# A change to a kernel

A Trainium2 kernel in raw Bass. Each change is traced through the code before it is run; then its result is given, and at the end why.

## The inputs

From the reference program:

~~~python
kernel_name = 'mk_decoder_preln_d1_seqx_r4_a886c4'
~~~

The reference program's inputs, by name, type and shape:

~~~text
x: float32 [4, 1024, 256]
ctx_1024: float32 [4, 77, 256]
L0_attn_WQ: float32 [256, 256]
L0_attn_WK: float32 [256, 256]
L0_attn_WO: float32 [256, 256]
L0_attn_Winv: float32 [256, 256]
L0_attn_U_b: float32 [256, 64]
L0_attn_V_b: float32 [256, 64]
L0_attn_W_b: float32 [256, 64]
L0_attn_bias_b: float32 [256]
L0_attn_U_t: float32 [256, 64]
L0_attn_V_t: float32 [256, 64]
L0_attn_W_t: float32 [256, 64]
L0_attn_X_t: float32 [256, 64]
L0_attn_bias_t: float32 [256]
L0_attn_alpha_bi: float32 []
L0_attn_alpha_tri: float32 []
L0_xattn_q_w: float32 [256, 256]
L0_xattn_k_w: float32 [256, 256]
L0_xattn_norm_w: float32 [256]
L0_xattn_gate_w: float32 [256, 256]
L0_xattn_gate_b: float32 [256]
L0_ffn_w_gate: float32 [704, 256]
L0_ffn_w_up: float32 [704, 256]
L0_ffn_w_down: float32 [256, 704]
~~~

## The kernel

This version passes the check below. Parts that the changes do not touch are left out, as marked.

~~~python
from contextlib import ExitStack
import concourse.bass as bass
from concourse import mybir
F32 = mybir.dt.float32
F32R = mybir.dt.float32r
BF16 = mybir.dt.bfloat16
I32 = mybir.dt.int32
ALU = mybir.AluOpType
ACT = mybir.ActivationFunctionType
AX = mybir.AxisListType
P = 128
LN_EPS = 1e-5
# ... lines 13 to 21 left out
GRID_FLOOR = 1.3 * 2.0 ** 22
MASKED = -1.0e30
# ... lines 24 to 30 stand in the diff
    C = ctx_in.shape[1]
    R = U_b.shape[1]
    I = w_gate.shape[0]
    KD = D // P
    TPB = S // P
    NT = B * TPB
    HALF = TPB // 2
    HTOK = HALF * P
    KI = -(-I // P)
    ILAST = I - (KI - 1) * P
    CHUNKS = [(lo, min(2 * P, I - lo)) for lo in range(0, I, 2 * P)]
# ... lines 42 to 45 left out
    PAD = C % 2
    OWN = PAD + C
    SCALE = float(D) ** -0.5
    assert D == 2 * P and HTOK == 512 and R == 64 and C <= P and NCH == 3 and I % QBLOCK == 0
    chunks = [[list(range(c, min(c + 4, i + 2))) for c in range(0, i + 2, 4)] for i in range(TPB)]
    chunk0 = [sum(len(c) for c in chunks[:i]) for i in range(TPB + 1)]
# ... lines 52 to 57 stand in the diff
            return ctx.enter_context(nc.sbuf_tensor(name, shape, dt))
        def sem(name):
            return ctx.enter_context(nc.semaphore(name))
        ident = sb("ident", [P, P])
# ... lines 62 to 66 left out
        inv_row = sb("inv_row", [P, S])
# ... lines 68 to 71 left out
        wq, wk, wo, winv, qw, kw, gw, woT, att_wT = (early[:, k, :].rearrange("p (j n) -> p j n", j=KD) for k in range(9))
        att_w = wq
        bb = sb("bb", [P, KD])
        bt = sb("bt", [P, KD])
# ... lines 76 to 79 left out
        ctx_rows = sb("ctx_rows", [C, B, D])
        out_w = sb("out_w", [P, D])
        bias_row = sb("bias_row", [P, D])
        ctx_keys = sb("ctx_keys", [P, KD, B * C])
        X = sb("X", [P, NT, D])
# ... lines 85 to 91 left out
        scan_rest = xn_sums[:, HALF * D + HTOK:HALF * D + 2 * HTOK]
        fwd_tri = sb("fwd_tri", [P, HTOK])
        inv_z = sb("inv_z", [P, HTOK])
# ... lines 95 to 97 left out
        sm = sb("sm", [P, 11, TPB])
        nrm = sb("nrm", [P, TPB, D])
        nT_h, nT_l = (sb(n, [P, KD, S], F32R) for n in ("nT_h", "nT_l"))
        keys_h, keys_l = (sb(n, [P, KD, OWN + S], F32R) for n in ("keys_h", "keys_l"))
# ... lines 102 to 122 left out
        wg_r = raw[:, 0:KI * D].rearrange("p (a n) -> p a n", a=KI)
        wu_r = raw[:, KI * D:2 * KI * D].rearrange("p (a n) -> p a n", a=KI)
# ... lines 125 to 145 left out
        xnT_h, xnT_l, proj_h, proj_l, att_h, att_l = rooms(parts, HTOK, HTOK, 7 * R, 7 * R, D, D)
        gwT_h, gwT_l = rooms(xq_parts, D, D)
        xn1 = hid[:, HALF:TPB, :]
        xnT1_h, xnT1_l = (t[:, :, :].rearrange("p k n -> p (k n)")[:, 0:KD * HTOK].rearrange("p (k n) -> p k n", k=KD)
                          for t in (keys_h, keys_l))
        FIRST_NT_BANK = (2, 3)
        prob_flat = prob[:, :, :].rearrange("p a n -> p (a n)")
        rkq, ub2, ut, xt, ctxT = rooms(prob_flat, 6 * R, 2 * R, R, R, B * C)
        rkq_g = rkq.rearrange("p k (g n) -> p k g n", g=2)
        def is_first(b):
            return isinstance(b, int) and b == 0
        def over(t, *shape):
            size, f = 1, t
            for n_ in shape:
                size *= n_
            if len(t.shape) == 3:
                f = t[:, :, :].rearrange("p a n -> p (a n)")
            elif len(t.shape) == 4:
# ... lines 164 to 191 left out
        ps = ctx.enter_context(nc.psum_tensor("ps", [P, 8, 512], F32))
# ... lines 193 to 197 left out
        w_in = [sem(f"w_in{k}") for k in range(6)]
# ... lines 199 to 202 left out
        prep_mm, prep_ev, prep_v = sem("prep_products"), sem("prep_copies"), sem("prep_vector")
        s_prep_chain = sem("prep_chain")
        s_inv_count = sem("inv_count")
        s_inv_spread = sem("inv_spread")
        s_inv_row = sem("inv_row")
# ... lines 208 to 217 left out
        s_proj_used = sem("proj_used")
# ... lines 219 to 224 stand in the diff
        s_stats2 = sem("stats2")
        s_mean_var2 = sem("mean_var2")
        s_factor_steps = sem("factor_steps")
        s_factors = sem("factors")
        s_hid_factors = sem("hid_factors")
        s_nrm = sem("nrm")
# ... lines 231 to 237 left out
        s_nT_l = sem("nT_l")
        s_keys_made = sem("keys_made")
        s_keys_h = sem("keys_h")
        s_keys_l = sem("keys_l")
# ... lines 242 to 261 left out
        s_pad_cleared = sem("pad_cleared")
# ... lines 263 to 315 left out
        def _(sp):
            def load(k, *pairs):
                for dst, src in pairs:
                    sp.dma_start(dst, src, allow_slow_non_contiguous=len(src.shape) == 2 and src.shape[1] <= KD).then_inc(w_in[k], 16)
            def load_x(b, halves=range(2)):
                for h in halves:
                    t = slice(h * HALF, (h + 1) * HALF)
# ... lines 323 to 331 stand in the diff
            load(3, (qw, rows(q_w)), (kw, rows(k_w)), (gw, rows(gate_w)),
                 (norm_col[:], norm_w.rearrange("(j p) -> p j", p=P)),
                 (norm_row[:], norm_w.rearrange("(a n) -> a n", a=1).broadcast_to([P, D])),
                 (gate_row[:], gate_b.rearrange("(a n) -> a n", a=1).broadcast_to([P, D])))
# ... lines 336 to 339 left out
            sp.wait_ge(s_pad_cleared, 1)
# ... lines 341 to 344 left out
            with sp.Fori(0, NT) as n:
                sp.wait_ge(s_out_ready, START + n + 1)
                sp.dma_start(out_v[n], X[:, n, :]).then_inc(s_stored, 16)
            sp.wait_ge(s_stored, 16 * NT)
        @block.gpsimd
        def _(pool):
# ... lines 351 to 374 left out
            def rstd_half(q, h):
                c = slice(h * HALF, (h + 1) * HALF)
                pool.wait_ge(s_mean_var1, q + 1)
                if not isinstance(q, int) or q >= 2:
                    pool.wait_ge(s_xn, q - 1)
                g.tensor_tensor(rstd1[:, c], mv[:, c, 1], powers[:, 0, 0:HALF], ALU.add).then_inc(s_var_eps1, 1)
                pool.wait_ge(s_var_eps1, q + 1)
                g.tensor_tensor(rstd1[:, c], rstd1[:, c], powers[:, 2, 0:HALF], ALU.pow)
                g.tensor_tensor(shift1[:, c], mv[:, c, 0], powers[:, 3, 0:HALF], ALU.mult).then_inc(s_neg_mean1, 1)
                pool.wait_ge(s_neg_mean1, q + 1)
                g.tensor_tensor(shift1[:, c], shift1[:, c], rstd1[:, c], ALU.mult).then_inc(s_rstd1, 1)
# ... lines 386 to 411 left out
            def values_half(b, h):
                q = b * 2 + h
                pool.wait_ge(s_nrm, q + 1)
                pool.wait_ge(s_pv, START + b * TPB)
                for i in range(h * HALF, (h + 1) * HALF):
                    last = g.tensor_tensor(V[:, i, :], nrm[:, i, :], norm_row[:], ALU.mult)
                last.then_inc(s_V, 1)
            def sum_half(b, h):
                q = b * 2 + h
                pool.wait_ge(s_hid, q + 1)
                for i in range(h * HALF, (h + 1) * HALF):
                    last = g.tensor_tensor(X[:, b * TPB + i, :], X[:, b * TPB + i, :], hid[:, i, :], ALU.add)
                last.then_inc(s_sum, 1)
# ... lines 425 to 463 left out
            def rstd3_part(part):
                c = NORM_PARTS[part]
                pool.wait_ge(s_mean_var3, (c.stop + TPB - 1) // TPB)
                g.tensor_tensor(rstd3[:, 0, c], mv3[:, c, 1], powers[:, 0, c], ALU.add).then_inc(s_rstd3, 1)
# ... lines 468 to 476 stand in the diff
                sum_half(b, 1)
                if not more:
# ... lines 479 to 499 left out
            def round_x(m):
# ... lines 501 to 509 left out
                g.tensor_tensor(room.rearrange("p (b k) -> p b k", k=QBLOCK), xy.rearrange("p (b k) -> p b k", k=QBLOCK),
# ... lines 511 to 526 stand in the diff
            def round_h(n):
# ... lines 528 to 533 left out
            def add_down(n):
                wait_apart(8, s_down_copied, START + n + 1)
                g.tensor_tensor(X[:, n, :], X[:, n, :], down_out, ALU.add).then_inc(s_out_ready, 1)
# ... lines 537 to 540 left out
            pool.wait_ge(s_pv, START + B * TPB)
# ... lines 542 to 564 left out
        def _(act):
# ... lines 566 to 568 left out
            def xnT_half(q, h):
                for j in range(2):
                    act.wait_ge(s_xn_turned, q * 2 + (j + 1))
                    act.wait_ge(s_proj, q * 4)
                    a.activation(xnT_h[:, :, j * 2 * P:(j + 1) * 2 * P],
                                 ps[:, 6 + j, :].rearrange("p (k n) -> p k n", k=KD), ACT.Copy).then_inc(s_xnT_h, 1)
            def nT_pair(b, j, banks=NT_BANK):
                act.wait_ge(s_nrm_turned, START + b * 4 + (j + 1))
                a.activation(nT_h[:, :, j * 2 * P:(j + 1) * 2 * P],
                             ps[:, banks[j], :].rearrange("p (k n) -> p k n", k=KD), ACT.Copy).then_inc(s_nT_h, 1)
            def keys_half(b, h):
                for m in range(KD):
                    act.wait_ge(s_keys_made, b * 4 + (h * 2 + m + 1))
                    a.activation(keys_h[:, m, OWN + h * HTOK:OWN + (h + 1) * HTOK], ps[:, KEYS_BANK[h] + m, :],
                                 ACT.Copy).then_inc(s_keys_h, 1)
            def ctx_keys_batch(b):
                act.wait_ge(s_nrm_turned, START + b * 4 + 1)
                carry()
                a.activation(keys_h[:, :, PAD:OWN], ctx_keys[:, :, bass.ds(b * C, C)], ACT.Copy).then_inc(s_ctx_keys_h, 1)
            carried = [0]
            def carry():
                k = carried[0]
                a.activation(act_carrier[:, k:k + 1], powers[:, 0, 0:1], ACT.Copy)
                carried[0] += 1
            def xn_half(b, q, h):
                act.wait_ge(s_rstd1, q + 1)
                act.wait_ge(s_xn_turned, q * 2)
                carry()
                for i in range(h * HALF, (h + 1) * HALF):
# ... lines 598 to 603 stand in the diff
                if not (isinstance(b, int) and b == 0):
# ... lines 605 to 614 stand in the diff
                if not (isinstance(b, int) and b == 0):
                    act.wait_ge(s_base, HALF + (b - 1) * TPB + (h + 1) * HALF)
                carry()
                for i in range(h * HALF, (h + 1) * HALF):
                    last = a.activation(hid[:, i, :], X[:, b * TPB + i, :], ACT.Identity, bias=sm[:, 9, i:i + 1],
                                        scale=sm[:, 1, i:i + 1])
                last.then_inc(s_hid, 1)
            def gate_tile(b, i):
                act.wait_ge(s_gz, b * TPB + (i + 1))
                act.wait_ge(s_base, b * TPB + (i + 1))
                a.activation(th[:, i % HALF, :], gz[:, i % 2, :], ACT.Tanh, scale=0.5).then_inc(s_tanh, 1)
                act.wait_ge(s_tanh, b * TPB + (i + 1))
                a.activation(th[:, i % HALF, :], th[:, i % HALF, :], ACT.Identity, bias=half[:, 0:1],
                             scale=0.5).then_inc(s_th, 1)
            def exp_tile(b, i):
# ... lines 630 to 633 left out
                L = (i + 2) * P
                a.activation(prob[:, i % 2, CTX0:L], flat[:, CTX0:L], ACT.Exp, bias=nbias[:, i:i + 1],
                             scale=1.0, accum_out=rsum[:, i:i + 1]).then_inc(s_exp, 1)
            def turn_tile(b, i):
# ... lines 638 to 673 left out
            def x_high(m, u, bank=4):
                act.wait_ge(s_xq_turned, m + 1)
                a.activation(xq_h[:, u, :, :], ps[:, bank, 0:KD * P].rearrange("p (k n) -> p k n", k=KD),
                             ACT.Copy).then_inc(s_xq_h, 1)
            def silu(n, c, first=False):
                lo, width = CHUNKS[c]
# ... lines 680 to 682 left out
                a.activation(sg[:, lo:lo + width], ps[:, c, 0:width], ACT.Silu).then_inc(s_silu, 1)
            def x_magnitude(m):
                act.wait_ge(s_xy, m + 1)
                a.activation(xsq, xy, ACT.Square, scale=GRID_SLOPE).then_inc(s_xsq, 1)
                act.wait_ge(s_xsq, m + 1)
                a.activation(xm, xsq, ACT.Identity, bias=mag_floor[:, 0:1]).then_inc(s_xmag, 1)
            def h_magnitude(n, first=False):
# ... lines 690 to 692 left out
                a.activation(hsq, hy, ACT.Square, scale=GRID_SLOPE).then_inc(s_hsq, 1)
                act.wait_ge(s_hsq, n + 1)
# ... lines 695 to 702 stand in the diff
                        xnT_half(b * 2 + (2 + i // 5), i // 5)
                    if i == (1 if is_first(b) else 0):
                        nT_pair(b, 2)
                        nT_pair(b, 3)
                    if not more and i == 2:
                        w_high(0)
# ... lines 709 to 722 stand in the diff
                            hid_half(b + 1, 0)
                        if i == TPB:
                            nT_pair(b + 1, 0)
# ... lines 726 to 729 left out
                    else:
# ... lines 731 to 745 left out
                        if i == TPB:
                            wd_copy(0)
# ... lines 748 to 754 stand in the diff
            for m in range(KD):
# ... lines 756 to 804 stand in the diff
            batch(B - 1, False)
            def down_turn(n, u):
                act.wait_ge(s_hq_turned, n + 1)
                act.wait_ge(s_down, START + n - 1)
                a.activation(hqT_h[u], flat[:, 5 * 512:5 * 512 + KI * P], ACT.Copy).then_inc(s_hqT, 1)
            def hq_twice(n):
                act.wait_ge(s_hq, n + 1)
                a.activation(hq_wide[:, I:KI * P], hq_wide[:, I - ILAST:I], ACT.Copy).then_inc(s_hq_twice, 1)
            def down_copy(n):
                act.wait_ge(s_down, START + n + 1)
                act.wait_ge(s_out_ready, START + n)
                a.activation(down_out, ps[:, 7, 0:D], ACT.Copy).then_inc(s_down_copied, 1)
# ... lines 817 to 870 left out
        def _(pe):
            mm = nc.tensor.matmul
            turn = nc.tensor.transpose
            def mm_parts(o, weights, moving, start, stop, **kw):
                (wh, wl), (mh, ml) = weights, moving
                mm(o, wh, mh, start=start, stop=False, **kw)
                mm(o, wh, ml, start=False, stop=False, **kw)
                return mm(o, wl, mh, start=False, stop=stop, **kw)
# ... lines 879 to 887 left out
            def spread_inv_count():
                pe.wait_ge(s_inv_count, 1)
                for h in range(2):
# ... lines 891 to 894 left out
                    last.then_inc(s_inv_spread, 1)
            def make_proj_w():
                pe.wait_ge(w_in[1], 16 * 5)
                pe.wait_ge(prep_v, 1)
                for m in range(KD):
                    c = slice(m * P, (m + 1) * P)
                    for g, w_ in enumerate((wk, wq)):
                        for k in range(KD):
                            last = mm(ps[:, m, g * 3 * R:(g + 1) * 3 * R], w_[:, k, c], rkq_g[:, k, g, :],
                                      start=(k == 0), stop=(k == KD - 1))
                last.then_inc(prep_mm, 1)
            def turn_weight(bank, w_):
                for j in range(KD):
# ... lines 908 to 923 stand in the diff
                                  start=(k == 0), stop=(k == KD - 1))
# ... lines 925 to 941 stand in the diff
                pe.wait_ge(s_xn, q + 1)
                if bank == 6 and h:
                    pe.wait_ge(s_x1, b * TPB + HALF)
                elif bank != 6:
                    pe.wait_ge(prep_v, 2)
                elif not isinstance(q, int) or q:
                    pe.wait_ge(s_keys_l, q * 2)
# ... lines 949 to 954 left out
            def proj_tiles(q, ts, banks=(6, 7, 6, 7), xT=(xnT_h, xnT_l)):
# ... lines 956 to 966 left out
            def y_half(b, h):
                pe.wait_ge(s_tri, b * 2 + (h + 1))
                if h == 0:
                    pe.wait_ge(s_proj_used, b * 8 + 4)
                else:
                    pe.wait_ge(s_proj_used, b * 8 + 8)
                for i in range(h * HALF, (h + 1) * HALF):
                    c = slice(i * P, (i + 1) * P)
                    o = ps[:, 6 + i % HALF // 2, (i % 2) * D:(i % 2 + 1) * D]
                    mm(o, ranks[:, c], out_w[:], start=True, stop=True).then_inc(s_y, 1)
            def turn_nrm(b, j, banks=NT_BANK):
                pe.wait_ge(s_nrm, b * 2 + (j // 2 + 1))
# ... lines 979 to 985 left out
            def keys_products(b, h):
                pe.wait_ge(s_nT_l, b * 4 + (h * 2 + 2))
                t = slice(h * HTOK, (h + 1) * HTOK)
                for m in range(KD):
                    c = slice(m * P, (m + 1) * P)
                    for k in range(KD):
                        last = mm_parts(ps[:, KEYS_BANK[h] + m, :], (att_h[:, k, c], att_l[:, k, c]),
                                        (nT_h[:, k, t], nT_l[:, k, t]), start=(k == 0), stop=(k == KD - 1))
                    last.then_inc(s_keys_made, 1)
            def gate_tile(b, i):
                if i >= 2 and i % 2 == 0:
                    pe.wait_ge(s_gz, b * TPB + i)
                c = slice(i * P, (i + 1) * P)
                for k in range(KD):
                    last = mm_parts(ps[:, 2, (i % 2) * D:(i % 2 + 1) * D], (nT_h[:, k, c], nT_l[:, k, c]),
                                    (gwT_h[:, k, :], gwT_l[:, k, :]), start=(k == 0), stop=(k == KD - 1))
                last.then_inc(s_gate, 1)
            def logits_tile(b, i):
                if i == 0:
                    pe.wait_ge(s_keys_l, b * 4 + 2)
# ... lines 1006 to 1008 left out
                if i == HALF:
                    pe.wait_ge(s_keys_l, b * 4 + 4)
# ... lines 1011 to 1013 left out
                L = (i + 2) * P
                for lo in [v for v in (CTX0 - PAD, 512, 1024) if v < L]:
                    hi = min(L, (lo // 512 + 1) * 512)
# ... lines 1017 to 1025 left out
            def turn_tile(b, i, which=(0, 1, 2)):
# ... lines 1027 to 1079 left out
            def x_turn(m, bank=4):
# ... lines 1081 to 1084 left out
                elif fixed and m == 2:
                    pe.wait_ge(s_probT, START + B * CPB)
# ... lines 1087 to 1092 left out
            def gate_up(n, u, c, first=False):
# ... lines 1094 to 1096 left out
                lo, width = CHUNKS[c]
                cols = slice(2 * lo, 2 * (lo + width))
                for k in range(KD):
                    last = mm_parts(ps[:, c, 0:2 * width], (xq_h[:, u, k, :], xq_l[:, u, k, :]),
                                    (wgu_h[:, k, cols], wgu_l[:, k, cols]), start=(k == 0), stop=(k == KD - 1))
# ... lines 1102 to 1109 stand in the diff
                        turn_tile(b, TPB - 1, (0, 1))
                        pe.wait_ge(s_w_h, 2 * KD)
                        pe.wait_ge(s_w_l, 2 * KD)
                        gate_up(0, 0, 0, first=True)
# ... lines 1114 to 1120 stand in the diff
                            proj_tiles(b * 2 + 2, (2, 3))
                        if i == 7:
                            proj_tiles(b * 2 + 3, (2, 3))
                        if i == TPB:
                            turn_nrm(b + 1, 0)
                            turn_nrm(b + 1, 1)
                            y_half(b + 1, 1)
                    if i == 0:
# ... lines 1129 to 1141 stand in the diff
                    if not more and i == 6:
                        x_turn(0, 6)
                        x_turn(1, 7)
                    if not more and i == TPB + 1:
                        gate_up(0, 0, 1, first=True)
                        gate_up(0, 0, 2, first=True)
                        turn_wd(2)
# ... lines 1149 to 1154 stand in the diff
                        if i == 3:
                            proj_tiles(b * 2 + 2, (0, 1))
# ... lines 1157 to 1163 left out
            def keep_warm(count, bank=1):
                for _ in range(count):
                    mm(ps[:, bank, :].rearrange("p (a n) -> p a n", n=P), ident16[:], ident16[:].unsqueeze(1).broadcast_to([P, 4, P]),
                       start=True, stop=True)
            pe.wait_ge(s_ident16, 1)
# ... lines 1169 to 1204 stand in the diff
            batch(B - 1, False)
            def h_turn(n, first=False):
                pe.wait_ge(s_hq_twice, n + 1)
                if first:
                    pe.wait_ge(s_w_l, 2 * KD + 1)
                    pe.wait_ge(s_mix1, START + B * TPB)
# ... lines 1211 to 1266 left out
        def _(ve):
# ... lines 1268 to 1275 left out
            def norm1_half(b, q, h):
# ... lines 1277 to 1287 left out
            def low(o, whole, high):
                return v.tensor_tensor(o, whole, high.bitcast(F32), ALU.subtract)
            def xnT_low(q):
                for j in range(2):
                    c = slice(j * 2 * P, (j + 1) * 2 * P)
                    ve.wait_ge(s_xnT_h, q * 2 + (j + 1))
                    low(xnT_l[:, :, c], ps[:, 6 + j, :].rearrange("p (k n) -> p k n", k=KD),
                        xnT_h[:, :, c]).then_inc(s_xnT_l, 1)
            def nT_low(b, pairs, banks=NT_BANK):
                for j in pairs:
                    c = slice(j * 2 * P, (j + 1) * 2 * P)
                    ve.wait_ge(s_nT_h, b * 4 + (j + 1))
                    low(nT_l[:, :, c], ps[:, banks[j], :].rearrange("p (k n) -> p k n", k=KD),
                        nT_h[:, :, c]).then_inc(s_nT_l, 1)
            def keys_low(b, h):
                c = slice(OWN + h * HTOK, OWN + (h + 1) * HTOK)
                for m in range(KD):
                    ve.wait_ge(s_keys_h, b * 4 + (h * 2 + m + 1))
                    low(keys_l[:, m, c], ps[:, KEYS_BANK[h] + m, :], keys_h[:, m, c]).then_inc(s_keys_l, 1)
            def ctx_keys_low(b):
                ve.wait_ge(s_ctx_keys_h, b + 1)
                low(keys_l[:, :, PAD:OWN], ctx_keys[:, :, bass.ds(b * C, C)], keys_h[:, :, PAD:OWN]).then_inc(s_ctx_keys_l, 1)
            def scan(q, h, o, bank, k):
                ve.wait_ge(s_proj, q * 4 + k)
                start = o[:, HTOK - 1:HTOK] if h else 0.0
                v.tensor_tensor_scan(o[:, :], ones[:].broadcast_to([P, HTOK]), ps[:, bank, :], start, ALU.mult,
                                     ALU.add).then_inc(s_proj_used, 1)
            def bi_half(b, q, h, bank=6):
                scan(q, h, scan_keys, bank, 1)
                ve.wait_ge(s_proj, q * 4 + 2)
                ve.wait_ge(s_proj_used, q * 4 + 1)
                v.tensor_tensor(fwd_tri[:], scan_keys[:], ps[:, bank + 1, :], ALU.mult).then_inc(s_proj_used, 1)
# ... lines 1320 to 1336 stand in the diff
                    n = b * TPB + i
# ... lines 1338 to 1347 stand in the diff
                last.then_inc(s_mean_var2, 1)
            def gate_tile(b, i):
                ve.wait_ge(s_gate, b * TPB + (i // 2 * 2 + 2))
                ve.wait_ge(s_factor_steps, b * 14 + (i // HALF + 1) * 7)
                if i >= 2:
                    ve.wait_ge(s_tanh, b * TPB + (i - 1))
                v.scalar_tensor_tensor(gz[:, i % 2, :], ps[:, 2, (i % 2) * D:(i % 2 + 1) * D], sm[:, 6, i:i + 1], gate_row[:],
                                       ALU.mult, ALU.add).then_inc(s_gz, 1)
            def max_tile(b, i):
                n = b * TPB + i
                ve.wait_ge(s_logits, n + 1)
                v.tensor_reduce(nbias[:, i:i + 1], flat[:, CTX0:(i + 2) * P], AX.X, ALU.max, negate=True).then_inc(s_neg_max, 1)
# ... lines 1360 to 1476 left out
            def step(n, u, done=4, left=3):
# ... lines 1478 to 1497 left out
                if done >= 1:
# ... lines 1499 to 1505 stand in the diff
                            tri_half(b + 1, b * 2 + 2, 0)
                        if i == 5:
                            x1_half(b + 1, 0)
                        if i == 7:
                            tri_half(b + 1, b * 2 + 3, 1)
                        if i == TPB:
                            nT_low(b + 1, (0, 1))
                            x1_half(b + 1, 1)
# ... lines 1514 to 1526 stand in the diff
                            bi_half(b + 1, b * 2 + 3, 1)
# ... lines 1528 to 1533 left out
                    if not more and i == TPB:
                        ve.wait_ge(s_probT, START + B * CPB)
# ... lines 1536 to 1563 left out
            ve.wait_ge(prep_mm, 1)
            inner = ps[:, 0, 0:2 * P].rearrange("p (j n) -> p j n", j=KD)
            v.tensor_copy(rkq[:, :, 5 * R:6 * R], inner[:, :, 0:R])
            v.tensor_copy(rkq[:, :, 2 * R:3 * R], inner[:, :, R:2 * R]).then_inc(prep_v, 1)
# ... lines 1568 to 1599 stand in the diff
            tri_half(0, 1, 1, 4)
# ... lines 1601 to 1616 stand in the diff
            batch(B - 2, True)
            batch(B - 1, False)
            def last_sum(n, bank=7):
                ve.wait_ge(s_down, START + n + 1)
                v.tensor_tensor(X[:, n, :], ps[:, bank, 0:D], X[:, n, :], ALU.add).then_inc(s_out_ready, 1)
# ... lines 1622 to 1710 left out
~~~

## The check

Each version is built for the chip and then run in the instruction-level simulator with its race detector on. The run must end, and the outputs must be finite and agree with the reference within bounds. A version can fail by a data race, a semaphore race, a deadlock, NaN or inf, wrong values, a read of memory that it has not written, or a refusal by the build. The simulator fills memory that was never written with NaN and refuses most reads of bytes that still belong to an earlier tile.

## Change 1, to the kernel above

~~~diff
--- before.py
+++ after.py
@@ -24,7 +24,8 @@
 START = 1
 RAW_PIECES = 5
 WARM_UP = (12, 7)
-FIRST_WARM = 5
+FIRST_WARM = 3
+FIRST_LOGITS = (2, 3)
 def decoder_layer(nc, x, ctx_in, WQ, WK, WO, Winv, U_b, V_b, W_b, bias_b, U_t, V_t, W_t, X_t, bias_t,
                   alpha_bi, alpha_tri, q_w, k_w, norm_w, gate_w, gate_b, w_gate, w_up, w_down, out):
     B, S, D = x.shape
@@ -52,6 +53,7 @@
     CPB = chunk0[TPB]
     NT_BANK = (0, 1, 6, 7)
     KEYS_BANK = (1, 6)
+    FIRST_GATES = [[], [], [], [], [4, 5], [], [6, 7], [], [], []]
     GATES = [[0, 1], [2, 3], [], [], [4, 5], [], [6, 7], [], [], []]
     with ExitStack() as ctx:
         def sb(name, shape, dt=F32):
@@ -219,6 +221,8 @@
         s_zE = sem("zE")
         s_tri = sem("tri")
         s_biased = sem("biased_input")
+        s_bias_made = sem("bias_made")
+        s_bias_row = sem("bias_row")
         s_att_w = sem("attention_weights")
         s_y = sem("y")
         s_x1 = sem("x1")
@@ -323,9 +327,9 @@
                     sp.dma_start(X[:, b * TPB + t.start:b * TPB + t.stop, :], x_v[b][:, t, :]).then_inc(x_in[h], 16)
             load_x(0, (0,))
             load(0, (winv, rows(Winv)), (rkq[:, :, 0:R], rows(W_b)), (rkq[:, :, 3 * R:4 * R], rows(V_b)))
-            load_x(0, (1,))
             load(1, (wq, rows(WQ)), (wk, rows(WK)), (rkq[:, :, 4 * R:5 * R], rows(V_t)), (rkq[:, :, R:2 * R], rows(W_t)),
                  (xt[:], rows(X_t)))
+            load_x(0, (1,))
             load(2, (wo, rows(WO)), (ub2[:, :, 0:R], rows(U_b)), (ut[:], rows(U_t)),
                  (bb[:], bias_b.rearrange("(j p) -> p j", p=P)), (bt[:], bias_t.rearrange("(j p) -> p j", p=P)),
                  (alphas[:, 0:1], alpha_bi.broadcast_to([P, 1])), (alphas[:, 1:2], alpha_tri.broadcast_to([P, 1])))
@@ -468,9 +472,12 @@
                 pool.wait_ge(s_rstd3, 2 * part + 1)
                 g.tensor_tensor(rstd3[:, 0, c], rstd3[:, 0, c], powers[:, 2, c], ALU.pow).then_inc(s_rstd3, 1)
             def batch(b, more, ahead=False):
-                sum_half(b, 0)
+                if not is_first(b):
+                    sum_half(b, 0)
                 values_half(b, 1)
                 base_tiles(b, (0, 1))
+                if is_first(b):
+                    rstd_half(3, 1)
                 base_tiles(b, (2, 3))
                 if more:
                     bias_half(b + 1, 0)
@@ -511,16 +518,17 @@
                                 xs[:, 1, :].unsqueeze(2).broadcast_to([P, XB, QBLOCK]), ALU.mult).then_inc(s_xq, 1)
             rstd_half(0, 0)
             rstd_half(1, 1)
-            pool.wait_ge(prep_ev, 3)
+            pool.wait_ge(s_bias_row, 1)
             bias_half(0, 0)
             bias_half(0, 1)
             factors_half(0, 0)
+            pool.wait_ge(w_in[3], 16 * 6)
+            pool.wait_ge(s_tri, 2)
+            values_half(0, 0)
+            sum_half(0, 0)
             factors_half(0, 1)
             rstd_half(2, 0)
-            rstd_half(3, 1)
-            pool.wait_ge(w_in[3], 16 * 6)
-            values_half(0, 0)
-            with pool.Fori(0, B - 2) as b:
+            for b in range(B - 2):
                 batch(b, True, ahead=True)
             batch(B - 2, True)
             batch(B - 1, False)
@@ -598,6 +606,14 @@
                     last = a.activation(xn[:, i % HALF, :], X[:, b * TPB + i, :], ACT.Identity,
                                         bias=shift1[:, i:i + 1], scale=rstd1[:, i:i + 1])
                 last.then_inc(s_xn, 1)
+            def norm2_tiles(b, lo, hi):
+                if is_first(b) and lo == HALF:
+                    act.wait_ge(s_factors, 2)
+                    carry()
+                for i in range(lo, hi):
+                    last = a.activation(nrm[:, i, :], X[:, b * TPB + i, :], ACT.Identity, bias=sm[:, 10, i:i + 1],
+                                        scale=sm[:, 7, i:i + 1])
+                return last
             def norm2_half(b, h):
                 q = b * 2 + h
                 act.wait_ge(s_factors, q + 1)
@@ -605,10 +621,7 @@
                     act.wait_ge(s_nrm_turned, START + q * 2 - 2)
                     act.wait_ge(s_V, START + q - 1)
                 carry()
-                for i in range(h * HALF, (h + 1) * HALF):
-                    last = a.activation(nrm[:, i, :], X[:, b * TPB + i, :], ACT.Identity, bias=sm[:, 10, i:i + 1],
-                                        scale=sm[:, 7, i:i + 1])
-                last.then_inc(s_nrm, 1)
+                norm2_tiles(b, h * HALF, (h + 1) * HALF).then_inc(s_nrm, 1)
             def hid_half(b, h):
                 q = b * 2 + h
                 act.wait_ge(s_hid_factors, q + 1)
@@ -695,8 +708,16 @@
                 a.activation(hm, hsq, ACT.Identity, bias=mag_floor[:, 0:1]).then_inc(s_hmag, 1)
             def batch(b, more, ahead=False):
                 for i in range(TPB + 2):
+                    if is_first(b) and i == 1:
+                        norm2_tiles(b, HALF, HALF + 2)
                     if i < TPB:
                         exp_tile(b, i)
+                    if is_first(b) and i == 0:
+                        gate_tile(b, 0)
+                    if is_first(b) and i == 1:
+                        norm2_tiles(b, HALF + 2, TPB).then_inc(s_nrm, 1)
+                    if is_first(b) and i == 2:
+                        gate_tile(b, 1)
                     if 1 <= i <= TPB:
                         turn_tile(b, i - 1)
                     if more and i in (2, 5):
@@ -709,14 +730,19 @@
                     if not more and i == 6:
                         x_high(0, 0, 6)
                         x_high(1, 1, 7)
-                    for t in GATES[i]:
+                    for t in FIRST_GATES[i] if is_first(b) else GATES[i]:
                         gate_tile(b, t)
-                    if i == 1:
+                    if i == 1 and not is_first(b):
                         keys_half(b, 1)
                     if i == (3 if more else 2):
                         hid_half(b, 1)
                     if more:
-                        if i in (1, 4):
+                        if is_first(b) and i == 2:
+                            xn_half(b + 1, 2, 0)
+                            keys_half(b, 1)
+                            gate_tile(b, 2)
+                            gate_tile(b, 3)
+                        if i in (1, 4) and not (is_first(b) and i == 1):
                             xn_half(b + 1, b * 2 + (2 + i // 4), i // 4)
                         if i == 6:
                             norm2_half(b + 1, 0)
@@ -748,7 +774,6 @@
                             wd_copy(1)
                             silu(0, 0, first=True)
             xn_half(0, 0, 0)
-            xnT_half(0, 0)
             act.wait_ge(w_in[1], 16 * 5)
             a.activation(proj_h[:, :, 5 * R:6 * R], xt[:], ACT.Copy)
             act.wait_ge(prep_mm, 2)
@@ -756,49 +781,50 @@
                 a.activation(pairs_of(proj_h[:, m, 0:4 * R]), bilinear_sums(m), ACT.Copy)
                 last = a.activation(pairs_of(proj_h[:, m, 3 * R:7 * R])[:, :, R:2 * R], trilinear_sums(m), ACT.Copy)
             last.then_inc(prep_ev, 1)
+            xnT_half(0, 0)
+            for h in range(2):
+                act.wait_ge(s_inv_spread, h + 1)
+                a.activation(inv_row[R:2 * R, h * HTOK:(h + 1) * HTOK], ps[R:2 * R, 4 + h, :], ACT.Copy).then_inc(s_inv_row, 1)
+            act.wait_ge(prep_mm, 3)
+            a.activation(woT, ps[:, 2, :].rearrange("p (j n) -> p j n", j=KD), ACT.Copy).then_inc(prep_ev, 1)
             act.wait_ge(s_rstd1, 2)
             carry()
             for i in range(HALF):
                 last = a.activation(xn1[:, i, :], X[:, HALF + i, :], ACT.Identity,
                                     bias=shift1[:, HALF + i:HALF + i + 1], scale=rstd1[:, HALF + i:HALF + i + 1])
             last.then_inc(s_xn, 1)
-            for h in range(2):
-                act.wait_ge(s_inv_spread, h + 1)
-                a.activation(inv_row[R:2 * R, h * HTOK:(h + 1) * HTOK], ps[R:2 * R, 4 + h, :], ACT.Copy).then_inc(s_inv_row, 1)
-            act.wait_ge(prep_mm, 3)
-            a.activation(woT, ps[:, 2, :].rearrange("p (j n) -> p j n", j=KD), ACT.Copy).then_inc(prep_ev, 1)
+            act.wait_ge(s_bias_made, 1)
+            a.activation(bias_row[:], ps[:, 3, 0:D], ACT.Copy).then_inc(s_bias_row, 1)
+            act.wait_ge(prep_mm, 4)
+            a.activation(out_w[:], ps[:, 2, 0:D], ACT.Copy).then_inc(prep_ev, 1)
             for j in range(2):
                 act.wait_ge(s_xn_turned, 2 + (j + 1))
                 a.activation(xnT1_h[:, :, j * 2 * P:(j + 1) * 2 * P],
                              ps[:, j, :].rearrange("p (k n) -> p k n", k=KD), ACT.Copy).then_inc(s_xnT_h, 1)
-            act.wait_ge(prep_mm, 4)
-            a.activation(out_w[:], ps[:, 2, 0:D], ACT.Copy)
-            a.activation(bias_row[:], ps[:, 2, D:2 * D], ACT.Copy).then_inc(prep_ev, 1)
             act.wait_ge(prep_mm, 5)
             for k in range(KD):
-                last = a.activation(ctxT[:, k, :], ps[:, 6 + k, 0:B * C], ACT.Copy)
+                last = a.activation(ctxT[:, k, :], ps[:, 4 + k, 0:B * C], ACT.Copy)
             last.then_inc(prep_ev, 1)
+            act.wait_ge(prep_mm, 6)
+            a.activation(gwT_h, ps[:, 2, :].rearrange("p (j n) -> p j n", j=KD), ACT.Copy).then_inc(prep_ev, 1)
             act.wait_ge(prep_v, 5)
             for m in range(KD):
                 a.activation(att_w[:, m, :], att_wT[:, m, :], ACT.Copy, scale=norm_col[:, m:m + 1])
                 last = a.activation(att_h[:, m, :], att_wT[:, m, :], ACT.Copy, scale=norm_col[:, m:m + 1])
             last.then_inc(s_att_w, 1)
-            act.wait_ge(prep_mm, 7)
-            a.activation(gwT_h, ps[:, 2, :].rearrange("p (j n) -> p j n", j=KD), ACT.Copy).then_inc(prep_ev, 1)
             norm2_half(0, 0)
+            nT_pair(0, 0, FIRST_NT_BANK)
+            nT_pair(0, 1, FIRST_NT_BANK)
             act.wait_ge(prep_mm, 8)
             for m in range(KD):
-                last = a.activation(ctx_keys[:, m, :], ps[:, 6 + m, 0:B * C], ACT.Copy)
+                last = a.activation(ctx_keys[:, m, :], ps[:, m, 0:B * C], ACT.Copy)
             last.then_inc(prep_ev, 1)
-            nT_pair(0, 0, FIRST_NT_BANK)
-            nT_pair(0, 1, FIRST_NT_BANK)
             act.wait_ge(prep_ev, 6)
             if PAD:
                 a.activation(keys_h[:, :, 0:PAD], ctx_keys[:, :, 0:PAD], ACT.Copy)
             a.activation(keys_h[:, :, PAD:OWN], ctx_keys[:, :, 0:C], ACT.Copy).then_inc(s_ctx_keys_h, 1)
             hid_half(0, 0)
             keys_half(0, 0)
-            norm2_half(0, 1)
             for b in range(B - 2):
                 batch(b, True, ahead=True)
             batch(B - 2, True)
@@ -908,16 +934,19 @@
                     for i in range(KD):
                         last = turn(ps[:, bank, j * D + i * P:j * D + (i + 1) * P], w_[:, i, j * P:(j + 1) * P], ident[:])
                 last.then_inc(prep_mm, 1)
-            def make_out_w():
+            def make_bias_row():
                 pe.wait_ge(prep_v, 3)
                 pe.wait_ge(prep_ev, 2)
                 for k in range(KD):
-                    mm(ps[:, 2, 0:D], ub2[:, k, :], woT[:, k, :], start=(k == 0), stop=(k == KD - 1))
+                    last = mm(ps[:, 3, 0:D], bt[:, k:k + 1].broadcast_to([P, P]), woT[:, k, :], start=(k == 0), stop=(k == KD - 1))
+                last.then_inc(s_bias_made, 1)
+            def make_out_w():
                 for k in range(KD):
-                    last = mm(ps[:, 2, D:2 * D], bt[:, k:k + 1].broadcast_to([P, P]), woT[:, k, :], start=(k == 0), stop=(k == KD - 1))
+                    last = mm(ps[:, 2, 0:D], ub2[:, k, :], woT[:, k, :], start=(k == 0), stop=(k == KD - 1))
                 last.then_inc(prep_mm, 1)
             def make_att_w():
                 pe.wait_ge(w_in[3], 16 * 6)
+                pe.wait_ge(s_bias_row, 1)
                 for m in range(KD):
                     for k in range(KD):
                         last = mm(ps[:, 3, m * D:(m + 1) * D], kw[:, k, m * P:(m + 1) * P], qw[:, k, :],
@@ -925,17 +954,17 @@
                 last.then_inc(prep_mm, 1)
             def turn_ctx():
                 pe.wait_ge(w_in[4], 16)
-                pe.wait_ge(s_proj_used, 2)
+                pe.wait_ge(s_proj_used, 4)
                 for k in range(KD):
                     for b in range(B):
-                        last = turn(ps[:, 6 + k, b * C:(b + 1) * C], ctx_rows[:, b, k * P:(k + 1) * P], ident[0:C, 0:C])
+                        last = turn(ps[:, 4 + k, b * C:(b + 1) * C], ctx_rows[:, b, k * P:(k + 1) * P], ident[0:C, 0:C])
                 last.then_inc(prep_mm, 1)
             def make_ctx_keys():
                 pe.wait_ge(prep_v, 5)
-                pe.wait_ge(s_x1, HALF)
+                pe.wait_ge(s_proj_used, 6)
                 for m in range(KD):
                     for k in range(KD):
-                        last = mm(ps[:, 6 + m, 0:B * C], att_wT[:, k, m * P:(m + 1) * P], ctxT[:, k, :],
+                        last = mm(ps[:, m, 0:B * C], att_wT[:, k, m * P:(m + 1) * P], ctxT[:, k, :],
                                   start=(k == 0), stop=(k == KD - 1))
                 last.then_inc(prep_mm, 1)
             def turn_xn(b, q, h, source=xn, bank=6):
@@ -1102,8 +1131,10 @@
                 last.then_inc(s_gate_up, 1)
             def batch(b, more, ahead=False):
                 for i in range(TPB + 2):
-                    if i < TPB:
+                    if i < TPB and not (is_first(b) and i in FIRST_LOGITS):
                         logits_tile(b, i)
+                    if is_first(b) and i == 0:
+                        keep_warm(FIRST_WARM, 4)
                     if more and i == 5:
                         y_half(b + 1, 0)
                     if not more and i == TPB:
@@ -1114,7 +1145,7 @@
                         turn_tile(b, TPB - 1, (2,))
                         turn_wd(0)
                         turn_wd(1)
-                    elif 1 <= i <= TPB:
+                    elif 1 <= i <= TPB and not (is_first(b) and i == 2):
                         turn_tile(b, i - 1)
                     if more:
                         if i == 4:
@@ -1129,13 +1160,15 @@
                         if not is_first(b):
                             turn_nrm(b, 2)
                             turn_nrm(b, 3)
+                    if not (i == 0 and is_first(b)):
+                        for t in GATES[i]:
+                            gate_tile(b, t)
                     if i == 1 and is_first(b):
-                        keep_warm(3, 5)
+                        logits_tile(b, 2)
+                        turn_tile(b, 1)
                         turn_nrm(b, 2)
                         turn_nrm(b, 3)
-                    for t in GATES[i]:
-                        gate_tile(b, t)
-                    if i == 1:
+                    if i == 1 and not is_first(b):
                         keys_products(b, 1)
                     if more and i == 6:
                         proj_tiles(b * 2 + 3, (0, 1))
@@ -1149,6 +1182,9 @@
                         x_turn(2)
                     if i >= 2:
                         pv_tile(b, i - 2)
+                    if i == 2 and is_first(b):
+                        keys_products(b, 1)
+                        logits_tile(b, 3)
                     if more:
                         if i == 2:
                             turn_xn(b + 1, b * 2 + 2, 0)
@@ -1169,36 +1205,37 @@
             keep_warm(WARM_UP[0])
             make_inner()
             keep_warm(WARM_UP[1])
+            make_proj_w()
             pe.wait_ge(s_const, 1)
             turn_xn(0, 0, 0)
-            make_proj_w()
             spread_inv_count()
             pe.wait_ge(w_in[2], 16 * 7)
             turn_weight(2, wo)
             pe.wait_ge(prep_v, 2)
             proj_tiles(0, (0, 1), (6, 7, 4, 5))
-            turn_xn(0, 1, 1, xn1, 0)
             pe.wait_ge(s_inv_row, 2)
             proj_tiles(0, (2, 3), (6, 7, 4, 5))
+            make_bias_row()
             make_out_w()
+            turn_xn(0, 1, 1, xn1, 0)
+            pe.wait_ge(prep_ev, 3)
+            y_half(0, 0)
             turn_ctx()
+            pe.wait_ge(w_in[3], 16 * 6)
+            turn_weight(2, gw)
             make_att_w()
+            proj_tiles(1, (0, 1), (0, 1, 4, 5), (xnT1_h, xnT1_l))
             pe.wait_ge(prep_ev, 4)
-            y_half(0, 0)
-            proj_tiles(1, (0, 1), (0, 1, 4, 5), (xnT1_h, xnT1_l))
-            pe.wait_ge(prep_ev, 3)
-            turn_weight(2, gw)
             proj_tiles(1, (2, 3), (0, 1, 4, 5), (xnT1_h, xnT1_l))
-            make_ctx_keys()
             pe.wait_ge(prep_v, 6)
             turn_nrm(0, 0, FIRST_NT_BANK)
             turn_nrm(0, 1, FIRST_NT_BANK)
-            pe.wait_ge(s_proj_used, 5)
-            keep_warm(FIRST_WARM, 0)
-            pe.wait_ge(prep_ev, 6)
+            make_ctx_keys()
             y_half(0, 1)
             pe.wait_ge(prep_v, 7)
             keys_products(0, 0)
+            gate_tile(0, 0)
+            gate_tile(0, 1)
             for b in range(B - 2):
                 batch(b, True, ahead=True)
             batch(B - 2, True)
@@ -1320,17 +1357,21 @@
             def tri_half(b, q, h, bank=6):
                 c = slice(h * HTOK, (h + 1) * HTOK)
                 scan(q, h, scan_rest, bank, 3)
+                ve.wait_ge(s_proj_used, q * 4 + 3)
+                v.tensor_tensor(inv_z[R:2 * R, :], scan_rest[R:2 * R, :], inv_row[R:2 * R, c], ALU.mult).then_inc(s_zE, 1)
                 ve.wait_ge(s_proj, q * 4 + 4)
-                ve.wait_ge(s_proj_used, q * 4 + 3)
                 v.scalar_tensor_tensor(inv_z[0:R, :], scan_rest[0:R, :], alphas[0:R, 0:1], ps[0:R, bank + 1, :], ALU.mult,
                                        ALU.mult).then_inc(s_proj_used, 1)
-                v.tensor_tensor(inv_z[R:2 * R, :], scan_rest[R:2 * R, :], inv_row[R:2 * R, c], ALU.mult).then_inc(s_zE, 1)
                 ve.wait_ge(s_proj_used, q * 4 + 4)
                 ve.wait_ge(s_y, b * TPB)
                 v.tensor_tensor(ranks[0:R, c], fwd_tri[0:R, :], inv_z[0:R, :], ALU.add)
                 ve.wait_ge(s_zE, q + 1)
                 v.tensor_tensor(ranks[R:2 * R, c], fwd_tri[R:2 * R, :], inv_z[R:2 * R, :], ALU.mult).then_inc(s_tri, 1)
             def x1_half(b, h):
+                x1_sums(b, h)
+                x1_stats(b, h)
+                x1_mean_var(b, h)
+            def x1_sums(b, h):
                 q = b * 2 + h
                 ve.wait_ge(s_biased, q + 1)
                 for i in range(h * HALF, (h + 1) * HALF):
@@ -1338,10 +1379,13 @@
                     ve.wait_ge(s_y, b * TPB + (i // 2 * 2 + 2))
                     v.scalar_tensor_tensor(X[:, n, :], ps[:, 6 + i % HALF // 2, (i % 2) * D:(i % 2 + 1) * D], inv_count[:, i:i + 1], X[:, n, :],
                                            ALU.mult, ALU.add).then_inc(s_x1, 1)
+            def x1_stats(b, h):
                 wait_apart(s_x1, b * TPB + (h + 1) * HALF)
                 for i in range(HALF):
                     last = v.bn_stats(st2[:, i, :], X[:, b * TPB + (h * HALF + i), :])
                 last.then_inc(s_stats2, 1)
+            def x1_mean_var(b, h):
+                q = b * 2 + h
                 wait_apart(s_stats2, q + 1)
                 for i in range(h * HALF, (h + 1) * HALF):
                     last = v.bn_aggr(mv2[:, i, :], st2[:, i % HALF, :])
@@ -1499,7 +1543,7 @@
                     h_rescaled(n - 1, 1 - u, first=(done == 1))
             def batch(b, more, ahead=False):
                 for i in range(TPB + 2):
-                    if 1 <= i < TPB:
+                    if 1 <= i < TPB and not (is_first(b) and i in FIRST_LOGITS):
                         max_tile(b, i)
                     if more:
                         if i == 4:
@@ -1514,13 +1558,25 @@
                             ctx_keys_low(b + 1)
                         if i == TPB + 1:
                             max_tile(b + 1, 0)
-                    for t in GATES[i]:
-                        gate_tile(b, t)
+                    if is_first(b) and i == 1:
+                        norm1_half(1, 2, 0)
+                        gate_tile(b, 2)
+                        max_tile(b, 2)
+                        v.memset(wg_r[:, KI - 1, :], 0.0)
+                        v.memset(wu_r[:, KI - 1, :], 0.0).then_inc(s_pad_cleared, 1)
+                    if is_first(b) and i == 2:
+                        gate_tile(b, 3)
+                        norm1_half(1, 3, 1)
+                        keys_low(b, 1)
+                        max_tile(b, 3)
+                    if not (is_first(b) and i == 1):
+                        for t in GATES[i]:
+                            gate_tile(b, t)
                     if i == (1 if is_first(b) else 0):
                         nT_low(b, (2, 3))
                     if not more and i == 1:
                         shift3(0)
-                    if i == 1:
+                    if i == 1 and not is_first(b):
                         keys_low(b, 1)
                     if more:
                         if i == 6:
@@ -1568,32 +1624,32 @@
             ve.wait_ge(s_const, 1)
             v.reciprocal(inv_count[:], tok[:]).then_inc(s_inv_count, 1)
             norm1_half(0, 1, 1)
-            xnT_low(0)
             ve.wait_ge(prep_ev, 1)
             for m in range(KD):
                 low(pairs_of(proj_l[:, m, 0:4 * R]), bilinear_sums(m), pairs_of(proj_h[:, m, 0:4 * R]))
                 low(pairs_of(proj_l[:, m, 3 * R:7 * R])[:, :, R:2 * R], trilinear_sums(m),
                     pairs_of(proj_h[:, m, 3 * R:7 * R])[:, :, R:2 * R])
             low(proj_l[:, :, 5 * R:6 * R], xt[:], proj_h[:, :, 5 * R:6 * R]).then_inc(prep_v, 1)
+            xnT_low(0)
             ve.wait_ge(w_in[2], 16 * 7)
             v.tensor_scalar(ub2[:, :, R:2 * R], ut[:], alphas[:, 1:2], None, ALU.mult)
             v.scalar_tensor_tensor(bb[:], bb[:], alphas[:, 0:1], bb[:], ALU.mult, ALU.add).then_inc(s_prep_chain, 1)
             ve.wait_ge(s_prep_chain, 1)
             v.scalar_tensor_tensor(bt[:], bt[:], alphas[:, 1:2], bb[:], ALU.mult, ALU.add).then_inc(prep_v, 2)
+            bi_half(0, 0, 0)
             ve.wait_ge(s_inv_row, 2)
-            bi_half(0, 0, 0)
             tri_half(0, 0, 0, 4)
             for j in range(2):
                 c = slice(j * 2 * P, (j + 1) * 2 * P)
                 ve.wait_ge(s_xnT_h, 2 + (j + 1))
                 low(xnT1_l[:, :, c], ps[:, j, :].rearrange("p (k n) -> p k n", k=KD), xnT1_h[:, :, c]).then_inc(s_xnT_l, 1)
-            ve.wait_ge(prep_mm, 6)
+            x1_half(0, 0)
+            ve.wait_ge(prep_mm, 7)
             ve.wait_ge(w_in[3], 16 * 6)
             for m in range(KD):
                 last = v.scalar_tensor_tensor(att_wT[:, m, :], ps[:, 3, m * D:(m + 1) * D], SCALE, norm_row[:],
                                               ALU.mult, ALU.mult)
             last.then_inc(prep_v, 1)
-            x1_half(0, 0)
             ve.wait_ge(prep_ev, 5)
             low(gwT_l, ps[:, 2, :].rearrange("p (j n) -> p j n", j=KD), gwT_h).then_inc(prep_v, 1)
             bi_half(0, 1, 1, 0)
@@ -1601,16 +1657,13 @@
             nT_low(0, (0, 1), FIRST_NT_BANK)
             ve.wait_ge(s_att_w, 1)
             low(att_l, att_w, att_h).then_inc(prep_v, 1)
-            x1_half(0, 1)
+            x1_sums(0, 1)
             ctx_keys_low(0)
             if PAD:
                 low(keys_l[:, :, 0:PAD], ctx_keys[:, :, 0:PAD], keys_h[:, :, 0:PAD])
+            x1_stats(0, 1)
             keys_low(0, 0)
-            norm1_half(1, 2, 0)
-            norm1_half(1, 3, 1)
-            ve.wait_ge(prep_mm, 8)
-            v.memset(wg_r[:, KI - 1, :], 0.0)
-            v.memset(wu_r[:, KI - 1, :], 0.0).then_inc(s_pad_cleared, 1)
+            x1_mean_var(0, 1)
             max_tile(0, 0)
             for b in range(B - 2):
                 batch(b, True, ahead=True)
~~~

### Trace

1. The diff, in order.
- Constants: `FIRST_WARM` goes from 5 to 3; `FIRST_LOGITS` and `FIRST_GATES` are new.
- New semaphores `s_bias_made` and `s_bias_row`.
- SP: `load_x(0, (1,))` moves behind load 1.
- Pool: `sum_half(0,0)` and `values_half(0,0)` come before `factors_half(0,1)`; `rstd_half(3,1)` moves into batch 0; the `Fori` becomes a Python range; waits on `s_bias_row` and `s_tri` 2 appear.
- Act: `norm2_tiles` is split out; in batch 0 the gates, norm2 second half and `keys_half(0,1)` are reordered; the prologue is reordered; `ctxT` is read from banks 4/5 and `ctx_keys` from banks 0/1.
- PE: `make_bias_row` (bank 3) is split from `make_out_w` (bank 2); `turn_ctx` uses banks 4/5; `make_ctx_keys` uses banks 0/1; the prologue and batch 0 are reordered; `gate_tile(0,0)` and `(0,1)` go before the batch; `pe.wait_ge(prep_ev, 6)` is removed.
- Vector: the `tri_half` order changes; `x1_half` is split; norm1 for batch 1 and the memsets move into batch 0.

2. Do the prep counts still name the right events? On PE, `prep_mm` counts inner 1, proj_w 2, wo 3, out_w 4, ctx 5, gw 6, att_w 7, ctx_keys 8. Act waits 2, 3, 4, 5, 6, 8 for matching copies, and Vector waits 7 for `att_wT`. `prep_ev` counts proj_h 1, woT 2, out_w 3, ctxT 4, gwT_h 5, ctx_keys 6. `prep_v` counts rkq 1, proj_l 2, bt adds 2 to reach 4, att_wT 5, gwT_l 6, att_l 7. `make_bias_row` waits `prep_v` 3, which only the bt step can pass. The counts agree.

3. Bias row: can bank 3 be overwritten before Act copies it? `make_att_w` has `pe.wait_ge(s_bias_row, 1)`, and Act increments that on the copy out of `ps[:, 3, 0:D]`. Pool waits on the same value before adding the bias. This one is ordered.

4. `turn_ctx` on banks 4/5: `pe.wait_ge(s_proj_used, 4)` covers `tri_half(0,0,0,4)`, whose increments 3 and 4 sit on the reads of banks 4 and 5. The next writer, `proj_tiles(1,(2,3))`, follows `prep_ev` 4, set by the ctxT copies. In the new `tri_half` order, `inv_z[R:2 * R]` is written after `s_proj_used` q*4+3 and read after `s_zE` q+1. Closed.

5. `y_half(0,1)` overwrites banks 6/7, which `x1_half(0,0)` reads, and the old `s_x1` wait in `make_ctx_keys` is gone. Does anything replace it? Vector runs `x1_stats(0,0)`, with `wait_apart(s_x1, 4)`, before `bi_half(0,1,1,0)` and `tri_half(0,1,1,4)`. `y_half(0,1)` waits `s_tri` 2 and `s_proj_used` 8, so the reads have finished by way of Vector's own wait.

6. Is there a cycle around Pool? `sum_half(0,0)` needs `s_hid` 1, which Act's `hid_half(0,0)` gives before the batch, needing only `factors_half(0,0)` from Pool. `factors_half(0,1)` follows, and then `norm2_tiles(0, 4, 6)` passes `s_factors` 2. `rstd_half(2,0)` waits for Vector's trip 1, which needs `s_logits` 2 first. Act's early `gate_tile(0,0)` waits `s_base` 1 while Pool's `base_tiles` follows `values_half(0,1)`, which waits `s_nrm` 2. The form `HALF + (b - 1) * TPB + ...` in `hid_half`, and `th[:, i % HALF]`, fit a starting value of HALF for `s_base`; the line that sets it is left out, so no hang is concluded.

7. `make_ctx_keys` now writes banks 0 and 1, as `ps[:, m, 0:B * C]`. The earlier readers of those banks are `bi_half(0,1,1,0)`, and `s_proj_used` 6 covers both. What follows on PE is `y_half(0, 1)`, `pe.wait_ge(prep_v, 7)`, `keys_products(0, 0)`. With `KEYS_BANK = (1, 6)`, the m=0 product goes to bank 1. Act reads bank 1 in `a.activation(ctx_keys[:, m, :], ps[:, m, 0:B * C], ACT.Copy)` at m=1, and its increment is `prep_ev` 6.

8. Does PE know that this copy is done? Its remaining waits are `s_tri` 2, `s_proj_used` 8, `prep_v` 7 and `s_nT_l` 2. `prep_v` 7 comes from Vector's `att_l`, which waits `s_att_w`, issued on Act before the ctx_keys copies. `s_nT_l` 2 rests on `s_nT_h` 2, from `nT_pair`, also before those copies. `s_proj_used` 8 and `s_tri` 2 come from Vector before that. None implies `prep_ev` 6. The removed `pe.wait_ge(prep_ev, 6)` was the only printed PE wait on that value. PE's start=True write to bank 1 and Act's read of bank 1 are unordered.

9. Next are the moved gates. PE prints `keys_products(0, 0)`, `gate_tile(0, 0)`, `gate_tile(0, 1)` back to back. `keys_products` at m=1 writes bank 1+1 = 2. `gate_tile` waits only `if i >= 2 and i % 2 == 0`, so i=0 and i=1 wait for nothing, and they write `ps[:, 2, 0:D]` and `ps[:, 2, D:2*D]` with start on k=0.

10. Who still reads bank 2? Act's `keys_half(0,0)` at m=1 waits `s_keys_made` 2 and copies `ps[:, KEYS_BANK[h] + m, :]` into `keys_h`; Vector's `keys_low(0,0)` at m=1 then reads the same bank after `s_keys_h` 2. Before the change, `logits_tile(b, 0)` preceded the gates with `pe.wait_ge(s_keys_l, b * 4 + 2)`, so both reads had finished. Now that wait comes after the gates, in trip 0 of batch. Act can start this read only after the last key matmul has incremented, just when PE begins the gate matmuls. The gates overwrite the keys, and the Trainium skill's PSUM page states that two engines in the same bank and quadrant at once raise a collision, not a stall.

11. The rest, briefly: gates 2 and 3 wait `s_gz` 2, and Vector's `gate_tile(0,2)` waits `s_gate` 4, so bank 2 is safe there. `keep_warm(FIRST_WARM, 4)` comes after `y_half(0,1)`, whose `s_proj_used` 8 covers the last printed reads of bank 4. Logits 2 and 3 need only the first half's keys: (3+2)*128 = 640 columns.

12. Ranking: the bank 2 overwrite in step 9 stands on every schedule, since nothing orders PE's gates with the two readers of the keys; the bank 1 overwrite in step 8 is a second unordered pair. Wrong keys would follow, but the race detector should object first. The forecast is a data race on PSUM.

Verdict before the run: it fails with a data race (chance of passing: 3 in 100).

### Result

The version failed with a data race.

~~~text
PsumBankConflict: PSUM bank conflict (core 0): PE WRITE(ps) and the earlier Activation READ(ps) both use PSUM bank 1, partitions 0-31, and nothing orders them: the earlier instruction is Activation instruction #40 and engine PE is only synchronized with Activation instructions through #38.
Prior Instruction I-1008 : ACT Activation out=[dt.float32@ctx_keys_set+308:[[616, 128], [1, 308]]] in=[dt.float32@ps_set+512:[[4096, 128], [1, 308]], 0, 1, 0] func=ActivationFunctionType.Copy  update:S[prep_copies]++1
Current Instruction I-2425 :  PE Matmult wait:S[nT_l]>=2 out=[dt.float32@ps_set+512:[[4096, 128], [1, 512]]] in=[dt.float32r@nT_h_set:[[2048, 128], [1, 512]], dt.float32r@parts_set+3840:[[5632, 128], [1, 128]]] start_tensor_calc=True stop_tensor_calc=False tile_size=(128, 128) tile_position=(0, 0) 
~~~

## Trying a fix

Step 8's pair: Activation #40 reads bank 1, PE's I-2425 writes it, and PE knows Activation only through #38; `prep_ev` 6 before `keys_products(0, 0)` orders them. Steps 9-10's gates need `s_keys_l` 2. `xnT_half(2, 0)` also precedes its producers on Act; it moves behind them.

~~~diff
--- before.py
+++ after.py
@@ -721,5 +721,5 @@
                     if 1 <= i <= TPB:
                         turn_tile(b, i - 1)
-                    if more and i in (2, 5):
+                    if more and i in (2, 5) and not (is_first(b) and i == 2):
                         xnT_half(b * 2 + (2 + i // 5), i // 5)
                     if i == (1 if is_first(b) else 0):
@@ -743,4 +743,5 @@
                             gate_tile(b, 2)
                             gate_tile(b, 3)
+                            xnT_half(b * 2 + 2, 0)
                         if i in (1, 4) and not (is_first(b) and i == 1):
                             xn_half(b + 1, b * 2 + (2 + i // 4), i // 4)
@@ -1234,5 +1235,7 @@
             y_half(0, 1)
             pe.wait_ge(prep_v, 7)
+            pe.wait_ge(prep_ev, 6)
             keys_products(0, 0)
+            pe.wait_ge(s_keys_l, 2)
             gate_tile(0, 0)
             gate_tile(0, 1)
~~~

Both PE waits rest on work that needs only earlier PE instructions, so they add no cycle. In batch 0, `xnT_half(2, 0)` needs PE's `turn_xn`, which waits `s_xn` 3 and `s_keys_l` 4; both now come from Act work in front of it. The main risk is left-out code: where Vector places `xnT_low(2)`, and overlaid buffers whose old ordering the reordering may have removed. Chance of passing: 63 in 100.

The patched version passed the check.

The run confirms the three hunks together: no race and no deadlock. None ran alone, so the bank 2 wait and the moved `xnT_half(2, 0)` rest on the printed code; the patched version was not run on a chip. The patch cures the fault. It gives up the overlap of the first key products with the context copies, and of gates 0 and 1 with the key reads.

## Why change 1 failed

A matmul may write a PSUM bank only when no other engine's access to the same quadrants of it can overlap the write, and only after the last read of the data that it replaces. The PSUM page of the Trainium skill gives the collision rule per bank and quadrant. Before the change, `pe.wait_ge(prep_ev, 6)` and banks 6/7 for the context keys protected this copy.

The same page says such an overlap raises an error and spoils data without arbitration, so a chip is exposed whenever the two coincide (not run).

The trace in hindsight. Steps 7 and 8 decided it; the message confirms their pair. Step 12 ranked "the bank 2 overwrite" first, but PE meets bank 1 at m=0, before m=1 and the gates. The bank 2 fault of steps 9 and 10 follows from the printed waits but was not reported; the patched version closes it with `pe.wait_ge(s_keys_l, 2)` before the gates.

Step 6 left the `s_base` start open on left-out lines. Its cycle search stayed at Pool and missed one on Act: in trip 2 `xnT_half(2, 0)` waits `s_xn_turned` 5, PE's `turn_xn` for it waits `s_xn` 3, and `xn_half(b + 1, 2, 0)`, which gives 3, comes later on Act. The patched version removes that cycle; no run showed it.

To carry over. When PSUM outputs move to other banks and a wait is dropped, list for each bank and quadrant the last access by each other engine, and check that the waits left on PE up to the next matmul there reach past that access.
